# A change to a kernel

A Trainium2 kernel in raw Bass. Each change is traced through the code before it is run; then its result is given, and at the end why.

## The inputs

From the reference program:

~~~python
kernel_name = 'mk_adj_preln_d2_adj_64_eb52b3'
_drawn_inputs = setup_inputs
def setup_inputs(seed: int = 0):
    np.random.seed(seed)
    _w = jnp.asarray
    def _rec_inputs():
        import jax
        import jax.numpy as jnp
        _gk = jax.random.key(seed)
        x = -0.006082 + 1.001 * jax.random.normal(jax.random.fold_in(_gk, 1), (128, 128, 64), jnp.float32)
        _a = jax.random.bernoulli(jax.random.fold_in(_gk, 2), 0.0625, (128, 128, 128))
        _a = jnp.logical_or(_a, jnp.swapaxes(_a, -1, -2))
        _a = jnp.logical_or(_a, jnp.eye(128, dtype=bool))
        _af = _a.astype(jnp.float32)
        _af = _af * jax.random.uniform(jax.random.fold_in(_gk, 3), (128, 128, 128), jnp.float32, 0.05, 4.42607)
        adj = _af
        return x, adj
    x, adj = _rec_inputs()
    def _L0_gnn_setup():
        import jax, jax.numpy as jnp
        import numpy as np
        key = jax.random.key(seed)
        ks = jax.random.split(key, 6)
        B, N, F, H, O = (2, 512, 64, 192, 64)
        x = jax.random.normal(ks[0], (B, N, F), dtype=jnp.float32)
        adj = jax.random.normal(ks[1], (B, N, N), dtype=jnp.float32)
        W1 = jax.random.normal(ks[2], (2 * F, H), dtype=jnp.float32) * (1.0 / np.sqrt(2 * F))
        b1 = jax.random.normal(ks[3], (H,), dtype=jnp.float32) * 0.02
        W2 = jax.random.normal(ks[4], (H, O), dtype=jnp.float32) * (1.0 / np.sqrt(H))
        b2 = jax.random.normal(ks[5], (O,), dtype=jnp.float32) * 0.02
        return {'x': x, 'adj': adj, 'W1': W1, 'b1': b1, 'W2': W2, 'b2': b2}
    _L0_gnn_all = _L0_gnn_setup()
    _L0_gnn_in = {k: v for k, v in _L0_gnn_all.items() if k in ('W1', 'b1', 'W2', 'b2', )}
    del _L0_gnn_all
    def _L1_gnn_setup():
        import jax, jax.numpy as jnp
        import numpy as np
        B, N, F_IN, F_OUT = (32, 2048, 64, 64)
        key = jax.random.key(seed)
        k1, k2, k3 = jax.random.split(key, 3)
        vertices = jax.random.normal(k1, (B, N, F_IN), dtype=jnp.float32)
        g_mat = jax.random.uniform(k2, (B, N, N), dtype=jnp.float32)
        W = jax.random.normal(k3, (F_OUT, F_IN), dtype=jnp.float32) * (1.0 / np.sqrt(F_IN))
        return {'vertices': vertices, 'g_mat': g_mat, 'W': W}
    _L1_gnn_all = _L1_gnn_setup()
    _L1_gnn_in = {k: v for k, v in _L1_gnn_all.items() if k in ('W', )}
    del _L1_gnn_all
    return {
        "x": x,
        "adj": adj,
        "L0_gnn_W1": _L0_gnn_in["W1"],
        "L0_gnn_b1": _L0_gnn_in["b1"],
        "L0_gnn_W2": _L0_gnn_in["W2"],
        "L0_gnn_b2": _L0_gnn_in["b2"],
        "L1_gnn_W": _L1_gnn_in["W"],
    }
def setup_inputs(seed=0):
    import zlib
    import numpy as np
    out = dict(_drawn_inputs(seed))
    spreads = {}
    factors = {}
    for name, (base, spread) in spreads.items():
        noise = np.random.default_rng([zlib.crc32(name.encode()), seed]).standard_normal(out[name].shape)
        drawn = base * np.exp(spread * noise) if base else spread * noise
        out[name] = jnp.asarray(drawn.astype(out[name].dtype))
    for name, factor in factors.items():
        out[name] = (out[name] * factor).astype(out[name].dtype)
    return out
~~~

## The kernel

This version passes the check below. Parts that the changes do not touch are left out, as marked.

~~~python
from contextlib import ExitStack
import concourse.bass as bass
from concourse import mybir
F32 = mybir.dt.float32
F16 = mybir.dt.float16
I32 = mybir.dt.int32
ALU = mybir.AluOpType
ACT = mybir.ActivationFunctionType
AX_X = mybir.AxisListType.X
EPS = 1e-5
SLOTS = 4
BANKS = 2
PER_BANK = SLOTS // BANKS
ROW_SLOTS = 3
RING = 3
REGULAR = 4
CHUNKS = REGULAR + 1
COVERED = REGULAR * SLOTS
PARTS = 8
GROUP = 2
QUAD = 4
HOT_RING = 6
BODY = 12
STORE = 4
def gnn_kernel(nc, x, adjT, W1a, W1b, b1, W2, b2, W3T, CONSTS, out):
    N, B, F = x.shape
    H = W1a.shape[1]
    O = W2.shape[1]
    H2 = H - N
    ROW = PER_BANK * H
    PER_PART = B // PARTS
    QUADS = PER_PART // QUAD
    GROUPS = PARTS // GROUP
    LOOPED = (N - COVERED) // SLOTS
    RECIPROCAL = 4096 // (2 * ROW_SLOTS) + 1
    assert N == 128 and 2 * F == N and B == N and F == O and N < H <= 256 and ROW <= 512 and 2 * H + 2 * O <= 512 and 4 * N <= 512
    assert BODY % 2 == 0 and CHUNKS * BODY % RING == 0 and REGULAR * BODY // 2 % HOT_RING == 0 and HOT_RING == REGULAR + 2 and ROW_SLOTS <= SLOTS and PER_BANK * H <= 512 and QUADS + 2 <= RING * BANKS
    with ExitStack() as ctx:
        def sb(name, shape, dt=F32):
            return ctx.enter_context(nc.sbuf_tensor(name, shape, dt))
        def sem(name):
            return ctx.enter_context(nc.semaphore(name))
        x_all = sb("x_all", [N, B, F])
        adj_all = sb("adj_all", [N, B, N])
        mask_all = sb("mask_all", [N, B, N], F16)
        code_kj = mask_all
        code_jk = sb("code_jk", [N, B, N], F16)
        w_parts = sb("w_parts", [N, 2, 3 * H], F16)
        w2a = sb("w2a", [N, O])
        w2b = sb("w2b", [H2, O])
        w3t = sb("w3t", [F, O])
        b2_rows = sb("b2_rows", [N, O])
        consts = sb("consts", [N, 3, N])
        before, ident, count = consts[:, 0, :], consts[:, 1, :], consts[:, 2, :]
        loop_codes = sb("loop_codes", [N, SLOTS])
        to_scale = sb("to_scale", [N, 4])
        to_scale_i = to_scale[:, :].bitcast(I32)
        ones_row = sb("ones_row", [1, N])
        ident_h = sb("ident_h", [N, N], F16)
        count_h = sb("count_h", [N, N], F16)
        ones_h = sb("ones_h", [N, N], F16)
        count_off = sb("count_off", [1, N], F16)
        ones = sb("ones", [N, N])
        half_power = sb("half_power", [N, 1])
        rstd1 = sb("rstd1", [N, B])
        shift1 = sb("shift1", [N, B])
        deg = sb("deg", [N, B])
        all_fit = sb("all_fit", [1, 1])
        any_loops = sb("any_loops", [1, 1], I32)
        loops = sb("loops", [1, 2, B], I32)
        first_row = sb("first_row", [N, B])
        end_row = sb("end_row", [N, B])
        first_code = sb("first_code", [N, B], F16)
        spare = sb("spare", [N, B])
# ... lines 75 to 77 left out
        P = sb("P", [N, 2, H])
        PQ = sb("PQ", [N, 2, 2, 2 * H], F16)
# ... lines 80 to 88 left out
        owned = scratch[:, 15 * B:16 * B]
        upto = scratch[:, 16 * B:17 * B]
        w_pq = scratch[:, 6 * B:6 * B + 3 * H]
        w1b = scratch[:, 19 * B:19 * B + H]
        coder = scratch[:, 21 * B:22 * B].bitcast(F16)[:, 0:N]
        mom = sb("mom", [N, 4, B])
        onehot_row = sb("onehot_row", [N, SLOTS, N], F16)
        from_first = sb("from_first", [N, N], F16)
        owner = sb("owner", [N, 2, N], F16)
        ownerT = sb("ownerT", [N, 2, N])
        code_row = sb("code_row", [N, N], F16)
        start = sb("start", [N, PER_BANK, H])
        acc = sb("acc", [N, 2, BANKS, ROW])
        relu_row = sb("relu_row", [N, ROW_SLOTS, H])
        sums_T = sb("sums_T", [N, 3, N])
        hmT, aggT = sums_T[:, 0:2, :], sums_T[0:F, 2, :]
        bias = sb("bias", [N, F])
        stats2 = sb("stats2", [N, 6])
        mv = sb("mv", [N, 2, 2])
        ve2 = sb("ve2", [N, 1])
        neg2 = sb("neg2", [N, 2])
        rstd2 = sb("rstd2", [N, 2])
        shift2 = sb("shift2", [N, 2])
        h2 = sb("h2", [N, 2, F])
        ring = ctx.enter_context(nc.psum_tensor("ring", [N, RING, BANKS, 512], F32))
        prep = ctx.enter_context(nc.psum_tensor("prep", [N, 512], F32))
        post = ctx.enter_context(nc.psum_tensor("post", [N, 512], F32))
        slots = [ring[:, k, :, :].rearrange("p a (s w) -> p a s w", s=PER_BANK)[:, :, :, 0:H] for k in range(RING)]
# ... lines 117 to 119 left out
        pq_ps, out1_ps, out2_ps = prep[:, 0:2 * H], prep[:, 2 * H:2 * H + O], prep[:, 2 * H + O:2 * H + 2 * O]
        sums_T_ps = post[:, 0:3 * N].rearrange("p (k n) -> p k n", k=3)
        h1T_ps = post[:, 3 * N:4 * N]
        code_row_ps, ownerT_ps = post[:, 0:N], post[:, N:2 * N]
# ... lines 124 to 128 left out
        weights_ready = sem("weights_ready")
# ... lines 130 to 160 left out
        rows_summed = sem("rows_summed")
        rows_ready = sem("rows_ready")
        onehot_row_ready = sem("onehot_row_ready")
        seeded = sem("seeded")
        gathered = sem("gathered")
        summed = sem("summed")
        relu_row_ready = sem("relu_row_ready")
        onehot_loop_ready = sem("onehot_loop_ready")
        loop_codes_ready = sem("loop_codes_ready")
        loop_seeded = sem("loop_seeded")
        loop_gathered = sem("loop_gathered")
        loop_summed = sem("loop_summed")
        half_ready = sem("half_ready")
        hm_ready = sem("hm_ready")
        half_row_ready = sem("half_row_ready")
        hm_row_ready = sem("hm_row_ready")
        sums_T_ready = sem("sums_T_ready")
        bias_ready = sem("bias_ready")
        xb_ready = sem("xb_ready")
        x1_ready = sem("x1_ready")
        stats2_ready = sem("stats2_ready")
        mv_ready = sem("mv_ready")
        ve2_ready = sem("ve2_ready")
        rstd2_ready = sem("rstd2_ready")
        neg2_ready = sem("neg2_ready")
        norm2_ready = sem("norm2_ready")
# ... lines 187 to 189 left out
        HOT_AT = ((0, 1, 2, 4), (1, 2, 3, 4))
        HEAD, TAIL = 3, 4
        LATE = PARTS - 1
        def lead(step, lo=-HEAD, hi=0):
            for b in range(lo, hi):
                step(b, b % BODY)
        def load_any(eng):
            eng.wait_ge(any_loops_ready, 1)
            return eng.snap(eng.value_load(any_loops[0:1, 0:1], min_val=0, max_val=1))
# ... lines 199 to 213 left out
        def exists(b):
            return not isinstance(b, int) or 0 <= b < B
        def place(u, i):
            return (CHUNKS * u + i) % RING
        def hot_place(pair, i):
            return (REGULAR * pair + i) % HOT_RING
        def load(eng, which, b):
            return eng.value_load(loops[0:1, which, bass.ds(b, 1)], min_val=0,
                                  max_val=LOOPED * (1 if which else B))
# ... lines 223 to 225 left out
        def wait_apart(eng, semaphore, value):
            if not isinstance(value, int):
                eng.reg_mov(until[eng.engine], value)
                eng.wait_ge(weights_ready, 1)
                value = until[eng.engine]
            eng.wait_ge(semaphore, value)
        block = ctx.enter_context(nc.Block())
        @block.sync
        def _(sp):
            sp.dma_start(consts[:, :, :], CONSTS).then_inc(consts_in, 16)
            for g in range(PARTS):
                b = slice(g * PER_PART, (g + 1) * PER_PART)
                sp.dma_start(adj_all[:, b, :], adjT[:, b, :]).then_inc(adj_in[g], 16)
                sp.dma_start(x_all[:, b, :], x[:, b, :]).then_inc(x_in[g], 16)
            with sp.Fori(0, B // STORE) as t:
                sp.wait_ge(y_ready, t * STORE + STORE)
                b = bass.ds(t * STORE, STORE)
                sp.dma_start(out[:, b, :], x_all[:, b, :]).then_inc(stored, 16)
            sp.wait_ge(stored, 16 * B // STORE)
        @block.tensor
        def _(pe):
            def codes(g):
                pe.wait_ge(mask_ready, g + 1)
                for q in range(QUADS):
                    quad = g * QUADS + q
                    later = not isinstance(g, int) or g > 0
                    if later:
                        pe.wait_ge(code_kj_ready, quad - QUADS + 1)
                    nc.tensor.matmul(bank[q], coder, mask_all[:, bass.ds(QUAD * quad, QUAD), :], start=True, stop=True)
                    if q >= 2 or later:
                        if isinstance(g, int) and quad - 2 >= LATE * QUADS:
                            pe.wait_ge(late_codes_ready, quad - 2 - LATE * QUADS + 1)
                        else:
                            pe.wait_ge(code_jk_ready, quad - 2 + 1)
                    for i in range(QUAD):
                        mask = mask_all[:, QUAD * quad + i, :]
                        last = nc.tensor.matmul(bank[QUADS + q % 2][:, i * N:(i + 1) * N], mask, coder, start=True, stop=True)
                    last.then_inc(codes_summed, 1)
# ... lines 264 to 266 left out
            nc.tensor.matmul(post[0:1, 0:N], to_scale[:, 0:1], ident, start=True,
                             stop=True).then_inc(largest_seen, 1)
            pe.wait_ge(largest_ready, 2)
            nc.tensor.matmul(post[:, N:N + 1], ones_row[:, :], to_scale[0:1, 1:2], start=True, stop=True).then_inc(largest_seen, 1)
            with pe.Fori(2, LATE) as g:
                codes(g)
            pe.wait_ge(weights_ready, 2)
            def slot(to, s):
                return slots[to][:, s // PER_BANK, s % PER_BANK, :]
            def gather(dst, parts, hot):
                for s, to in enumerate(dst):
                    for part in range(2):
                        last = nc.tensor.matmul(to, hot(s), parts[:, part, H:2 * H], start=False, stop=(part == 1),
                                                skip_group_check=True)
                return last
            def step(b, u, looped=False):
                main = exists(b)
                parts = PQ[:, u % 2]
                for i in range(CHUNKS):
                    if main:
                        if i == 0:
                            pe.wait_ge(pq_ready, b + 1)
                        if i < REGULAR:
                            if u % 2 == 0:
                                pe.wait_ge(onehot_ready, b * (REGULAR // 2) + i + 1)
                            dst = [slot(place(u, i), s) for s in range(SLOTS)]
                            hot = lambda s: onehot[:, hot_place(u // 2, i), s, u % 2, :]
                            pe.wait_ge(seeded, b * REGULAR + i + 1)
                        else:
                            pe.wait_ge(p_part_ready, b + 1)
                            pe.wait_ge(summed, b * REGULAR + 2)
                            dst = [row_slots[place(u, i)][:, s, :] for s in range(ROW_SLOTS)]
                            for bank_ in range(BANKS):
# ... lines 300 to 304 left out
                            pe.wait_ge(onehot_row_ready, b + 1)
                            hot = lambda s: onehot_row[:, s, :]
                        gather(dst, parts, hot).then_inc(gathered, 1)
                    if i == 0 and main:
                        pe.wait_ge(owner_ready, b + 1)
                        if exists(b - 2):
                            pe.wait_ge(sums_T_ready, b - 1)
                        else:
                            pe.wait_ge(h1T_ready, b + 2)
                        own = owner[:, u % 2, :]
                        nc.tensor.matmul(code_row_ps, code_jk[:, b, :], own, start=True, stop=False)
                        nc.tensor.matmul(code_row_ps, first_code[:, bass.ds(b, 1)].broadcast_to([N, N]), own, start=False, stop=False)
                        nc.tensor.matmul(code_row_ps, ones_h[0:1, :], count_off[:, :], start=False, stop=True)
                        nc.tensor.matmul(ownerT_ps, own, ident_h[:, :], start=True, stop=True).then_inc(rows_summed, 1)
                    if i == 1:
                        if exists(b - 5):
                            pe.wait_ge(y_ready, b - 4)
                        elif exists(b - 3):
                            pe.wait_ge(x1_ready, b - 2)
                        elif exists(b):
                            pe.wait_ge(pq_ready, b + 1)
                        if exists(b + 1):
                            pe.wait_ge(h1T_ready, b + 2)
                            for part in range(2):
                                nc.tensor.matmul(pq_ps, h1T[:, :], w_parts[:, part, 0:2 * H], start=(part == 0), stop=False,
                                                 skip_group_check=True)
                            last = nc.tensor.matmul(pq_ps[:, 0:H], ones_h[:, :], w_parts[:, 0, 2 * H:3 * H], start=False, stop=True,
                                                    skip_group_check=True)
                        if exists(b - 2):
                            pe.wait_ge(sums_T_ready, b - 1)
                            nc.tensor.matmul(out1_ps, hmT[:, 0, :], w2a[:, :], start=True, stop=False)
                            last = nc.tensor.matmul(out1_ps, hmT[0:H2, 1, :], w2b[:, :], start=False, stop=True)
                        if exists(b - 4):
                            pe.wait_ge(sums_T_ready, b - 1)
                            last = nc.tensor.matmul(out2_ps, aggT[:, :], w3t[:, :], start=True, stop=True)
                        if exists(b + 1) or exists(b - 2) or exists(b - 4):
                            last.then_inc(mixed, 1)
                    if i == 3:
                        if main:
                            pe.wait_ge(rows_ready, b + 1)
                        if exists(b + 2):
                            pe.wait_ge(h1_split, b + 3)
                            last = nc.tensor.matmul(h1T_ps, h1_parts[:, u % 2, :, :], ident_h[:, :], start=True, stop=True)
                        if exists(b - 1):
                            pe.wait_ge(hm_ready, b)
                            pe.wait_ge(hm_row_ready, b)
                            hm, hm_row = acc[:, (u + 1) % 2, 0, :], relu_row[:, :, :].rearrange("p s h -> p (s h)")
                            for k, h in enumerate((slice(0, N), slice(N, 2 * N))):
                                nc.tensor.matmul(sums_T_ps[:, k, :], hm[:, h], ident, start=True, stop=False)
                                last = nc.tensor.matmul(sums_T_ps[:, k, :], hm_row[:, h], ownerT[:, (u + 1) % 2, :], start=False, stop=True)
                        if exists(b - 3):
                            pe.wait_ge(h2_ready, b - 2)
                            last = nc.tensor.matmul(sums_T_ps[:, 2, :], h2[:, :, :], adj_all[:, b - 3, :], start=True, stop=True)
                        if exists(b + 2) or exists(b - 1) or exists(b - 3):
                            last.then_inc(transposed, 1)
                if main and looped:
                    first, n = load(nc.tensor, 0, b), load(nc.tensor, 1, b)
                    with nc.tensor.If(n > 0):
                        with nc.tensor.Fori(0, n) as k:
                            pe.wait_ge(onehot_loop_ready, first + k + 1)
                            pe.wait_ge(loop_seeded, first + k + 1)
                            gather([slot(place(u, CHUNKS), s) for s in range(SLOTS)], parts, lambda s: onehot_row[:, s, :]).then_inc(loop_gathered, 1)
            lead(step, hi=-1)
            codes(LATE)
# ... lines 369 to 372 left out
            nc.tensor.matmul(tables[:, 0, :], ones[:, :], rows, start=True, stop=True)
            nc.tensor.matmul(tables[:, 1, :], rows, ones[:, :], start=True, stop=True).then_inc(rows_summed, 1)
            def write_ring(banks):
                for k in banks:
                    last = nc.tensor.matmul(bank[k], ident_h[:, :], code_jk[:, 0:QUAD, :], start=True, stop=True)
                return last
# ... lines 379 to 382 left out
            nc.tensor.matmul(tables[:, 2, :], upto, owned, start=True, stop=True)
            nc.tensor.matmul(tables[:, 3, :], too_many, before, start=True, stop=True).then_inc(owned_sums, 1)
            write_ring(range(QUADS, RING * BANKS - 1))
            some = load_any(nc.tensor)
            pe.wait_ge(tables_ready, 1)
            write_ring([RING * BANKS - 1]).then_inc(ring_ready, 1)
            graphs(nc.tensor, step, some)
        @block.scalar
        def _(act):
            with nc.allow_non_contiguous_dma("small weights"):
                for dst, src in ((w_pq[0:F, 0:H], W1a), (w_pq[F:2 * F, 0:H], W1a), (w1b[0:F], W1b), (w1b[F:2 * F], W1b),
                                 (w_pq[:, 2 * H:3 * H], b1.partition_broadcast(N))):
                    act.dma_start(dst, src).then_inc(first_weights_in, 16)
                for dst, src in ((w2a[:, :], W2[0:N, :]), (w2b[:, :], W2[N:H, :]), (w3t[:, :], W3T),
                                 (b2_rows[:, :], b2.partition_broadcast(N))):
                    act.dma_start(dst, src).then_inc(weights_in, 16)
            def codes(g):
                for q in range(QUADS):
                    quad = g * QUADS + q
                    b = bass.ds(QUAD * quad, QUAD)
                    wait_apart(act, codes_summed, quad + 1)
                    nc.scalar.copy(code_kj[:, b, :], bank[q].rearrange("p (b j) -> p b j", b=QUAD)).then_inc(code_kj_ready, 1)
                    if not isinstance(g, int) or g < LATE:
                        nc.scalar.copy(code_jk[:, b, :], bank[QUADS + q % 2].rearrange("p (b k) -> p b k", b=QUAD)).then_inc(code_jk_ready, 1)
            def seed(to, src):
                return nc.scalar.copy(slots[to], src.unsqueeze(1).unsqueeze(1).broadcast_to([N, BANKS, PER_BANK, H]))
            def start_sums(b):
                nc.scalar.activation(start[:, 0, :], pq_ps[:, 0:H], ACT.Relu, scale=spare[:, bass.ds(b, 1)]).then_inc(start_ready, 1)
            def step(b, u, looped=False):
                main = exists(b)
                for i in range(CHUNKS):
                    if main and i < REGULAR:
                        if i == 0:
                            act.wait_ge(p_ready, b + 1)
                        if i in (0, 1) and exists(b - 1):
                            act.wait_ge(summed, b * REGULAR - 1 + i)
                        if i == 2 and exists(b - 1):
                            act.wait_ge(relu_row_ready, b)
                        if i == 3:
                            act.wait_ge(summed, b * REGULAR + 1)
                        seed(place(u, i), P[:, u % 2, :]).then_inc(seeded, 1)
                    if i == 0 and exists(b + 1):
# ... lines 425 to 428 left out
                    if i == 0 and (exists(b - 2) or exists(b - 4)):
# ... lines 430 to 432 left out
                        parts = slice(0 if exists(b - 2) else 2, 3 if exists(b - 4) else 2)
                        nc.scalar.copy(sums_T[:, parts, :], sums_T_ps[:, parts, :]).then_inc(sums_T_ready, 1)
                    if i == 1 and exists(b - 1):
                        act.wait_ge(gathered, b * CHUNKS)
                        if exists(b - 2):
                            act.wait_ge(transposed, b + 2)
                        nc.scalar.activation(relu_row[:, :, :], row_slots[place(u, -1)], ACT.Relu).then_inc(relu_row_ready, 1)
                    if i == 1 and main:
                        act.wait_ge(rows_summed, b + 2)
# ... lines 442 to 444 left out
                        if exists(b - 2):
                            act.wait_ge(transposed, b + 2)
                        nc.scalar.copy(ownerT[:, u % 2, :], ownerT_ps).then_inc(rows_ready, 1)
                    if i == 3 and exists(b + 1):
                        act.wait_ge(mixed, b + 2)
# ... lines 450 to 469 left out
                if main and looped:
                    first, n = load(nc.scalar, 0, b), load(nc.scalar, 1, b)
                    with nc.scalar.If(n > 0):
                        act.wait_ge(summed, b * REGULAR + 3)
                        with nc.scalar.Fori(0, n) as k:
                            wait_apart(act, loop_summed, first + k + 1)
                            seed(place(u, CHUNKS), P[:, u % 2, :]).then_inc(loop_seeded, 1)
                        wait_apart(act, loop_summed, first + n + 1)
                        act.reg_mov(until[act.engine], first + n)
            codes(0)
# ... lines 480 to 496 left out
        @block.vector
        def _(dve):
            done = [0]
            def chain(ins):
                done[0] += 1
                ins.then_inc(dve_step, 1)
                dve.wait_ge(dve_step, done[0])
            nc.vector.memset(ones[:, :], 1.0)
            nc.vector.memset(ones_row[:, :], 1.0)
            nc.vector.memset(half_power[:, :], -0.5)
            nc.vector.memset(ones_h[:, :], 1.0)
            nc.vector.memset(h2[:, 1, :], 0.0)
            nc.vector.memset(start[:, :, :], 0.0).then_inc(loop_summed, 1)
            dve.wait_ge(consts_in, 16)
            nc.vector.tensor_tensor(upto, before, ident, ALU.add)
            nc.vector.scalar_tensor_tensor(coder, before, 2.0, ident, ALU.mult, ALU.add)
            nc.vector.tensor_scalar(count_h[:, :], count, 1.0, None, ALU.mult)
            nc.vector.tensor_scalar(count_off[:, :], count[0:1, :], -2.0 * ROW_SLOTS, None, ALU.mult)
            nc.vector.tensor_scalar(ident_h[:, :], ident, 1.0, None, ALU.mult).then_inc(weights_ready, 1)
            def mask(g):
                b = slice(g * PER_PART, (g + 1) * PER_PART)
                dve.wait_ge(adj_in[g], 16)
                nc.vector.tensor_scalar(mask_all[:, b, :], adj_all[:, b, :], 0.0, None, ALU.is_gt).then_inc(mask_ready, 1)
            def scale():
                dve.wait_ge(first_weights_in, 16 * 5)
                nc.vector.tensor_scalar(w_pq[:, H:2 * H], w1b, -1.0, None, ALU.mult)
                chain(nc.vector.tensor_tensor(w_pq[:, 0:H], w_pq[:, 0:H], w1b, ALU.add))
                nc.vector.tensor_reduce(to_scale[:, 0:1], w_pq[:, :], AX_X, ALU.max, apply_absolute_value=True).then_inc(largest_ready, 1)
                dve.wait_ge(largest_seen, 1)
                nc.vector.tensor_reduce(to_scale[0:1, 1:2], post[0:1, 0:N], AX_X, ALU.max).then_inc(largest_ready, 1)
                dve.wait_ge(largest_seen, 2)
                chain(nc.vector.tensor_copy(to_scale[:, 2:3], post[:, N:N + 1]))
# ... lines 529 to 534 left out
                chain(nc.vector.scalar_tensor_tensor(w_parts[:, 1, :], w_pq[:, :], to_scale[:, 2:3], w_parts[:, 0, :], ALU.mult,
                                                     ALU.subtract))
                nc.vector.tensor_copy(w_parts[F:2 * F, 0, 2 * H:3 * H], w_parts[F:2 * F, 1, 2 * H:3 * H]).then_inc(weights_ready, 1)
            def late_codes(g):
                for q in range(QUADS):
                    b = slice((g * QUADS + q) * QUAD, (g * QUADS + q + 1) * QUAD)
                    dve.wait_ge(codes_summed, g * QUADS + q + 1)
                    nc.vector.tensor_copy(code_jk[:, b, :], bank[QUADS + q % 2].rearrange("p (b k) -> p b k", b=QUAD)).then_inc(late_codes_ready, 1)
            def second_part(b, u):
                nc.vector.tensor_tensor(PQ[:, u % 2, 1, H:2 * H], pq_ps[:, H:2 * H], PQ[:, u % 2, 0, H:2 * H],
                                        ALU.subtract).then_inc(pq_ready, 1)
            m_even, m_odd, s_even, s_odd = (stats1[:, :, k] for k in (1, 4, 2, 5))
            for g in range(PARTS):
# ... lines 548 to 557 left out
                    scale()
                dve.wait_ge(stats1_ready, g // GROUP + 1)
                b = slice((g - GROUP + 1) * PER_PART, (g + 1) * PER_PART)
                nc.vector.tensor_tensor(mom[:, 0, b], m_even[:, b], m_odd[:, b], ALU.add)
                nc.vector.tensor_tensor(mom[:, 1, b], m_even[:, b], m_odd[:, b], ALU.subtract)
                chain(nc.vector.tensor_tensor(mom[:, 2, b], s_even[:, b], s_odd[:, b], ALU.add))
                nc.vector.tensor_scalar(mom[:, 0, b], mom[:, 0, b], -0.5, None, ALU.mult)
                nc.vector.tensor_scalar(mom[:, 2, b], mom[:, 2, b], 1.0 / F**3, EPS / F**2, ALU.mult, ALU.add)
                chain(nc.vector.scalar_tensor_tensor(mom[:, 3, b], mom[:, 1, b], 0.25 / F**2, mom[:, 1, b], ALU.mult, ALU.mult))
                nc.vector.tensor_tensor(mom[:, 3, b], mom[:, 3, b], mom[:, 2, b], ALU.add).then_inc(moments_ready, 1)
            dve.wait_ge(weights_in, 16 * 4)
            nc.vector.tensor_scalar(w2a[:, :], w2a[:, :], to_scale[:, 3:4], None, ALU.mult)
            nc.vector.tensor_scalar(w2b[:, :], w2b[:, :], to_scale[0:H2, 3:4], None, ALU.mult).then_inc(weights_ready, 1)
            late_codes(PARTS - 1)
            dve.wait_ge(code_jk_ready, LATE * QUADS)
            dve.wait_ge(late_codes_ready, (PARTS - LATE) * QUADS)
            chain(nc.vector.tensor_scalar(rows_i, code_jk[:, :, N - 1], float(1 + 2 * (ROW_SLOTS - 1 - COVERED)), float(RECIPROCAL),
                                          ALU.add, ALU.mult))
            chain(nc.vector.tensor_scalar(rows_i, rows_i, 12, None, ALU.arith_shift_right))
            nc.vector.tensor_scalar(rows, rows_i, 0.0, None, ALU.max).then_inc(rows_counted, 1)
            chain(nc.vector.tensor_scalar(edges_i, code_jk[:, :, N - 1], 1.0, None, ALU.add))
            chain(nc.vector.tensor_scalar(edges_i, edges_i, 1, None, ALU.arith_shift_right))
            chain(nc.vector.tensor_copy(deg[:, :], edges_i))
            dve.wait_ge(p_ready, 1)
            second_part(0, 0)
# ... lines 583 to 585 left out
            nc.vector.tensor_scalar(too_many, tables[:, 1, :], float(N), None, ALU.is_gt)
            nc.vector.tensor_tensor(owned, rows, fits, ALU.mult).then_inc(owned_ready, 1)
            dve.wait_ge(owned_ready, 1)
            chain(nc.vector.tensor_reduce(all_fit[:, :], fits[0:1, :], AX_X, ALU.min))
            nc.vector.tensor_scalar(any_loops[:, :], all_fit[:, :], -1.0, 1.0, ALU.mult, ALU.add).then_inc(any_loops_ready, 1)
            chain(nc.vector.scalar_tensor_tensor(spare[:, :], owned, -float(ROW_SLOTS), deg[:, :], ALU.mult, ALU.add))
            chain(nc.vector.scalar_tensor_tensor(spare[:, :], fits, float(SLOTS * LOOPED), spare[:, :], ALU.mult, ALU.add))
# ... lines 593 to 597 left out
            chain(nc.vector.tensor_tensor(first_row[:, :], tables[:, 2, :], owned, ALU.subtract))
            nc.vector.tensor_scalar(first_code[:, :], first_row[:, :], 2.0 * ROW_SLOTS, None, ALU.mult).then_inc(tables_ready, 1)
            dve.wait_ge(tables_ready, 1)
            def hot(b, u, i, s):
                return nc.vector.tensor_scalar(onehot[:, hot_place(u // 2, i), s, :, :], code_kj[:, bass.ds(b, 2), :],
                                               2.0 * (SLOTS * i + s) + 1.0, None, ALU.is_equal)
            def prepare(b, u, i):
                if i in HOT_AT[u % 2] and exists(b - u % 2 + 2):
                    k = u % 2 * REGULAR + HOT_AT[u % 2].index(i)
                    for s in range(2):
                        last = hot(b - u % 2 + 2, u - u % 2 + 2, k // 2, k % 2 * 2 + s)
                        if k % 2 * 2 + s == SLOTS - 1:
                            last.then_inc(onehot_ready, 1)
            def consume(u, to, first):
                sums = acc[:, u % 2].rearrange("p a (s h) -> p a s h", h=H)
                so_far = start[:, :, :].unsqueeze(1).broadcast_to([N, BANKS, PER_BANK, H]) if first else sums
                return nc.vector.scalar_tensor_tensor(sums, slots[to], 0.0, so_far, ALU.max, ALU.subtract if first else ALU.add)
            def step(b, u, looped=False):
                main = exists(b)
                at = bass.ds(b + 1, 1)
                for i in range(CHUNKS):
# ... lines 619 to 635 left out
                    if i == 0 and exists(b + 1):
                        if main:
                            dve.wait_ge(owner_ready, b + 1)
                        nc.vector.tensor_scalar(from_first[:, :], count_h[:, :], first_row[:, at], None, ALU.is_ge).then_inc(from_ready, 1)
                    if i == 1 and exists(b + 1):
                        dve.wait_ge(from_ready, b + 2)
                        nc.vector.scalar_tensor_tensor(owner[:, (u + 1) % 2, :], count_h[:, :], end_row[:, at], from_first[:, :], ALU.is_lt,
                                                       ALU.mult).then_inc(owner_ready, 1)
                    if i == 2 and main:
                        dve.wait_ge(rows_ready, b + 1)
                        for s in range(ROW_SLOTS):
                            last = nc.vector.tensor_scalar(onehot_row[:, s, :], code_row[:, :], 2.0 * (COVERED + s) + 1.0, None,
                                                           ALU.is_equal)
                        last.then_inc(onehot_row_ready, 1)
                    if i == 3 and exists(b - 2):
                        dve.wait_ge(xb_ready, b - 1)
                        dve.wait_ge(mixed, b + 2)
                        if exists(b + 1):
                            dve.wait_ge(start_ready, b + 2)
                        nc.vector.tensor_tensor(x_all[:, b - 2, :], x_all[:, b - 2, :], out1_ps, ALU.add).then_inc(x1_ready, 1)
                    if i == 4 and exists(b - 4):
                        dve.wait_ge(mixed, b + 2)
                        nc.vector.tensor_tensor(x_all[:, b - 4, :], x_all[:, b - 4, :], out2_ps, ALU.add).then_inc(y_ready, 1)
                    if i == REGULAR:
                        prepare(b, u, i)
# ... lines 661 to 663 left out
                if main and looped:
                    first, n = load(nc.vector, 0, b), load(nc.vector, 1, b)
                    with nc.vector.If(n > 0):
                        with nc.vector.Fori(0, n) as k:
                            edges = bass.ds(k * SLOTS + COVERED, SLOTS)
                            wait_apart(dve, summed, b * REGULAR + REGULAR)
                            dve.wait_ge(gathered, b * CHUNKS + CHUNKS)
                            nc.vector.tensor_scalar(loop_codes[:, :], count_h[:, edges], 2.0, 1.0, ALU.mult,
                                                    ALU.add).then_inc(loop_codes_ready, 1)
                            wait_apart(dve, loop_codes_ready, first + k + 1)
                            for s in range(SLOTS):
                                last = nc.vector.tensor_scalar(onehot_row[:, s, :], code_kj[:, b, :],
                                                               loop_codes[:, s:s + 1], None, ALU.is_equal)
                            last.then_inc(onehot_loop_ready, 1)
                            dve.wait_ge(loop_summed, first + k + 1)
                            dve.wait_ge(loop_gathered, first + k + 1)
                            consume(u, place(u, CHUNKS), False).then_inc(loop_summed, 1)
            lead(step)
            graphs(nc.vector, step, load_any(nc.vector))
        @block.gpsimd
        def _(pool):
            def step(b, u, looped=False):
                if exists(b - 1):
                    if looped:
                        pool.wait_ge(loop_summed, load(nc.gpsimd, 0, b - 1) + load(nc.gpsimd, 1, b - 1) + 1)
                    pool.wait_ge(summed, b * REGULAR)
                    half = acc[:, (u + 1) % 2, 0, :]
                    nc.gpsimd.tensor_tensor(half, half, acc[:, (u + 1) % 2, 1, :], ALU.add).then_inc(half_ready, 1)
                    pool.wait_ge(half_ready, b)
                    nc.gpsimd.tensor_tensor(half[:, 0:H], half[:, 0:H], half[:, H:2 * H], ALU.add).then_inc(hm_ready, 1)
                if exists(b - 1):
                    pool.wait_ge(relu_row_ready, b)
                    sums = relu_row[:, 0, :]
                    for s in range(1, ROW_SLOTS):
                        last = nc.gpsimd.tensor_tensor(sums, sums, relu_row[:, s, :], ALU.add)
                        if s < ROW_SLOTS - 1:
                            last.then_inc(half_row_ready, 1)
                            pool.wait_ge(half_row_ready, (b - 1) * (ROW_SLOTS - 2) + s)
                    last.then_inc(hm_row_ready, 1)
                if exists(b - 3):
                    k = (u + 1) % 2
                    wait_apart(pool, mv_ready, b - 2)
                    nc.gpsimd.tensor_scalar(ve2[:, :], mv[:, k, 1:2], EPS, None, ALU.add).then_inc(ve2_ready, 1)
                    nc.gpsimd.tensor_scalar(neg2[:, k:k + 1], mv[:, k, 0:1], -1.0, None, ALU.mult).then_inc(neg2_ready, 1)
                    pool.wait_ge(ve2_ready, b - 2)
                    if exists(b - 4):
                        pool.wait_ge(norm2_ready, b - 3)
                    if exists(b - 5):
                        pool.wait_ge(h2_ready, b - 4)
                    nc.gpsimd.tensor_tensor(rstd2[:, k:k + 1], ve2[:, :], half_power[:, :], ALU.pow).then_inc(rstd2_ready, 1)
                    pool.wait_ge(neg2_ready, b - 2)
                    pool.wait_ge(rstd2_ready, b - 2)
                    nc.gpsimd.tensor_tensor(shift2[:, k:k + 1], neg2[:, k:k + 1], rstd2[:, k:k + 1], ALU.mult).then_inc(norm2_ready, 1)
                if exists(b + 1):
                    pool.wait_ge(p_ready, b + 2)
                    nc.gpsimd.tensor_tensor(PQ[:, (u + 1) % 2, 1, 0:H], P[:, (u + 1) % 2, :], PQ[:, (u + 1) % 2, 0, 0:H],
                                            ALU.subtract).then_inc(p_part_ready, 1)
                if exists(b - 1):
                    wait_apart(pool, h1_ready, b)
                    if exists(b - 2):
                        pool.wait_ge(xb_ready, b - 1)
                    nc.gpsimd.tensor_tensor(bias[:, :], b2_rows[:, :], deg[:, bass.ds(b - 1, 1)].broadcast_to([N, F]),
                                            ALU.mult).then_inc(bias_ready, 1)
                    wait_apart(pool, bias_ready, b)
                    nc.gpsimd.tensor_tensor(x_all[:, b - 1, :], x_all[:, b - 1, :], bias[:, :], ALU.add).then_inc(xb_ready, 1)
                if exists(b + 3):
                    if exists(b + 1):
                        pool.wait_ge(transposed, b + 2)
                    wait_apart(pool, h1_ready, b + 4)
                    nc.gpsimd.tensor_scalar(h1_parts[:, (u + 1) % 2, 0, :], h1[:, (u + 1) % 2, :], 1.0, None, ALU.mult).then_inc(h1_part_ready, 1)
                    pool.wait_ge(h1_part_ready, b + 4)
                    nc.gpsimd.tensor_tensor(h1_parts[:, (u + 1) % 2, 1, :], h1[:, (u + 1) % 2, :], h1_parts[:, (u + 1) % 2, 0, :],
                                            ALU.subtract).then_inc(h1_split, 1)
            for g in range(GROUPS):
                b = slice(g * GROUP * PER_PART, (g + 1) * GROUP * PER_PART)
                pool.wait_ge(moments_ready, g + 1)
                nc.gpsimd.tensor_tensor(rstd1[:, b], mom[:, 3, b], half_power[:, :].broadcast_to([N, GROUP * PER_PART]),
                                        ALU.pow).then_inc(pool_step, 1)
                pool.wait_ge(pool_step, g + 1)
                nc.gpsimd.tensor_tensor(shift1[:, b], mom[:, 0, b], rstd1[:, b], ALU.mult).then_inc(norm1_ready, 1)
                if g > 0 and g < GROUPS - 1:
                    lead(step, lo=g - 1 - HEAD, hi=g - HEAD)
# ... lines 746 to 750 left out
def kernel(x, adj, L0_gnn_W1, L0_gnn_b1, L0_gnn_W2, L0_gnn_b2, L1_gnn_W):
# ... lines 752 to 754 left out
    F = x.shape[2]
    N = x.shape[1]
# ... lines 757 to 769 left out
    args = [nc.dram_tensor(n + "_dram", a.shape, mybir.dt.from_np(a.dtype), kind="ExternalInput").ap()
            for n, a in arrays.items()]
    out = nc.dram_tensor("out_dram", arrays["x_nbf"].shape, F32, kind="ExternalOutput").ap()
# ... lines 773 to 776 left out
~~~

## The check

Each version is built for the chip and then run in the instruction-level simulator with its race detector on. The run must end, and the outputs must be finite and agree with the reference within bounds. A version can fail by a data race, a semaphore race, a deadlock, NaN or inf, wrong values, a read of memory that it has not written, or a refusal by the build. The simulator fills memory that was never written with NaN and refuses most reads of bytes that still belong to an earlier tile.

## Change 1, to the kernel above

~~~diff
--- before.py
+++ after.py
@@ -47,8 +47,8 @@
         code_jk = sb("code_jk", [N, B, N], F16)
         w_parts = sb("w_parts", [N, 2, 3 * H], F16)
         w2a = sb("w2a", [N, O])
-        w2b = sb("w2b", [H2, O])
-        w3t = sb("w3t", [F, O])
+        w2b = sb("w2b", [N, O])
+        w3t = sb("w3t", [N, O])
         b2_rows = sb("b2_rows", [N, O])
         consts = sb("consts", [N, 3, N])
         before, ident, count = consts[:, 0, :], consts[:, 1, :], consts[:, 2, :]
@@ -59,7 +59,7 @@
         ident_h = sb("ident_h", [N, N], F16)
         count_h = sb("count_h", [N, N], F16)
         ones_h = sb("ones_h", [N, N], F16)
-        count_off = sb("count_off", [1, N], F16)
+        count_off = sb("count_off", [N, N], F16)
         ones = sb("ones", [N, N])
         half_power = sb("half_power", [N, 1])
         rstd1 = sb("rstd1", [N, B])
@@ -98,10 +98,11 @@
         ownerT = sb("ownerT", [N, 2, N])
         code_row = sb("code_row", [N, N], F16)
         start = sb("start", [N, PER_BANK, H])
-        acc = sb("acc", [N, 2, BANKS, ROW])
+        acc_space = sb("acc", [N, 2, BANKS * ROW + N - H2])
+        acc = acc_space[:, :, 0:BANKS * ROW].rearrange("p g (a w) -> p g a w", a=BANKS)
         relu_row = sb("relu_row", [N, ROW_SLOTS, H])
         sums_T = sb("sums_T", [N, 3, N])
-        hmT, aggT = sums_T[:, 0:2, :], sums_T[0:F, 2, :]
+        hmT, aggT = sums_T[:, 0:2, :], sums_T[:, 2, :]
         bias = sb("bias", [N, F])
         stats2 = sb("stats2", [N, 6])
         mv = sb("mv", [N, 2, 2])
@@ -170,8 +171,6 @@
         loop_seeded = sem("loop_seeded")
         loop_gathered = sem("loop_gathered")
         loop_summed = sem("loop_summed")
-        half_ready = sem("half_ready")
-        hm_ready = sem("hm_ready")
         half_row_ready = sem("half_row_ready")
         hm_row_ready = sem("hm_row_ready")
         sums_T_ready = sem("sums_T_ready")
@@ -314,7 +313,7 @@
                         own = owner[:, u % 2, :]
                         nc.tensor.matmul(code_row_ps, code_jk[:, b, :], own, start=True, stop=False)
                         nc.tensor.matmul(code_row_ps, first_code[:, bass.ds(b, 1)].broadcast_to([N, N]), own, start=False, stop=False)
-                        nc.tensor.matmul(code_row_ps, ones_h[0:1, :], count_off[:, :], start=False, stop=True)
+                        nc.tensor.matmul(code_row_ps, ones_h[:, :], count_off[:, :], start=False, stop=True)
                         nc.tensor.matmul(ownerT_ps, own, ident_h[:, :], start=True, stop=True).then_inc(rows_summed, 1)
                     if i == 1:
                         if exists(b - 5):
@@ -333,7 +332,7 @@
                         if exists(b - 2):
                             pe.wait_ge(sums_T_ready, b - 1)
                             nc.tensor.matmul(out1_ps, hmT[:, 0, :], w2a[:, :], start=True, stop=False)
-                            last = nc.tensor.matmul(out1_ps, hmT[0:H2, 1, :], w2b[:, :], start=False, stop=True)
+                            last = nc.tensor.matmul(out1_ps, hmT[:, 1, :], w2b[:, :], start=False, stop=True)
                         if exists(b - 4):
                             pe.wait_ge(sums_T_ready, b - 1)
                             last = nc.tensor.matmul(out2_ps, aggT[:, :], w3t[:, :], start=True, stop=True)
@@ -346,12 +345,16 @@
                             pe.wait_ge(h1_split, b + 3)
                             last = nc.tensor.matmul(h1T_ps, h1_parts[:, u % 2, :, :], ident_h[:, :], start=True, stop=True)
                         if exists(b - 1):
-                            pe.wait_ge(hm_ready, b)
+                            if looped:
+                                pe.wait_ge(loop_summed, load(nc.tensor, 0, b - 1) + load(nc.tensor, 1, b - 1) + 1)
+                            pe.wait_ge(summed, b * REGULAR)
                             pe.wait_ge(hm_row_ready, b)
-                            hm, hm_row = acc[:, (u + 1) % 2, 0, :], relu_row[:, :, :].rearrange("p s h -> p (s h)")
-                            for k, h in enumerate((slice(0, N), slice(N, 2 * N))):
-                                nc.tensor.matmul(sums_T_ps[:, k, :], hm[:, h], ident, start=True, stop=False)
-                                last = nc.tensor.matmul(sums_T_ps[:, k, :], hm_row[:, h], ownerT[:, (u + 1) % 2, :], start=False, stop=True)
+                            hm_row = relu_row[:, :, :].rearrange("p s h -> p (s h)")
+                            for k in range(2):
+                                for s in range(SLOTS):
+                                    hm = acc_space[:, (u + 1) % 2, s * H + k * N:s * H + (k + 1) * N]
+                                    nc.tensor.matmul(sums_T_ps[:, k, :], hm, ident, start=(s == 0), stop=False, is_transpose=True)
+                                last = nc.tensor.matmul(sums_T_ps[:, k, :], hm_row[:, k * N:(k + 1) * N], ownerT[:, (u + 1) % 2, :], start=False, stop=True)
                         if exists(b - 3):
                             pe.wait_ge(h2_ready, b - 2)
                             last = nc.tensor.matmul(sums_T_ps[:, 2, :], h2[:, :, :], adj_all[:, b - 3, :], start=True, stop=True)
@@ -393,7 +396,7 @@
                 for dst, src in ((w_pq[0:F, 0:H], W1a), (w_pq[F:2 * F, 0:H], W1a), (w1b[0:F], W1b), (w1b[F:2 * F], W1b),
                                  (w_pq[:, 2 * H:3 * H], b1.partition_broadcast(N))):
                     act.dma_start(dst, src).then_inc(first_weights_in, 16)
-                for dst, src in ((w2a[:, :], W2[0:N, :]), (w2b[:, :], W2[N:H, :]), (w3t[:, :], W3T),
+                for dst, src in ((w2a[:, :], W2[0:N, :]), (w2b[0:H2, :], W2[N:H, :]), (w3t[0:F, :], W3T),
                                  (b2_rows[:, :], b2.partition_broadcast(N))):
                     act.dma_start(dst, src).then_inc(weights_in, 16)
             def codes(g):
@@ -506,12 +509,16 @@
             nc.vector.memset(half_power[:, :], -0.5)
             nc.vector.memset(ones_h[:, :], 1.0)
             nc.vector.memset(h2[:, 1, :], 0.0)
+            nc.vector.memset(w2b[H2:N, :], 0.0)
+            nc.vector.memset(w3t[F:N, :], 0.0)
+            nc.vector.memset(count_off[:, :], 0.0)
+            nc.vector.memset(acc_space[:, :, BANKS * ROW:], 0.0)
             nc.vector.memset(start[:, :, :], 0.0).then_inc(loop_summed, 1)
             dve.wait_ge(consts_in, 16)
             nc.vector.tensor_tensor(upto, before, ident, ALU.add)
             nc.vector.scalar_tensor_tensor(coder, before, 2.0, ident, ALU.mult, ALU.add)
             nc.vector.tensor_scalar(count_h[:, :], count, 1.0, None, ALU.mult)
-            nc.vector.tensor_scalar(count_off[:, :], count[0:1, :], -2.0 * ROW_SLOTS, None, ALU.mult)
+            nc.vector.tensor_scalar(count_off[0:1, :], count[0:1, :], -2.0 * ROW_SLOTS, None, ALU.mult)
             nc.vector.tensor_scalar(ident_h[:, :], ident, 1.0, None, ALU.mult).then_inc(weights_ready, 1)
             def mask(g):
                 b = slice(g * PER_PART, (g + 1) * PER_PART)
@@ -567,7 +574,7 @@
                 nc.vector.tensor_tensor(mom[:, 3, b], mom[:, 3, b], mom[:, 2, b], ALU.add).then_inc(moments_ready, 1)
             dve.wait_ge(weights_in, 16 * 4)
             nc.vector.tensor_scalar(w2a[:, :], w2a[:, :], to_scale[:, 3:4], None, ALU.mult)
-            nc.vector.tensor_scalar(w2b[:, :], w2b[:, :], to_scale[0:H2, 3:4], None, ALU.mult).then_inc(weights_ready, 1)
+            nc.vector.tensor_scalar(w2b[0:H2, :], w2b[0:H2, :], to_scale[0:H2, 3:4], None, ALU.mult).then_inc(weights_ready, 1)
             late_codes(PARTS - 1)
             dve.wait_ge(code_jk_ready, LATE * QUADS)
             dve.wait_ge(late_codes_ready, (PARTS - LATE) * QUADS)
@@ -684,14 +691,6 @@
         def _(pool):
             def step(b, u, looped=False):
                 if exists(b - 1):
-                    if looped:
-                        pool.wait_ge(loop_summed, load(nc.gpsimd, 0, b - 1) + load(nc.gpsimd, 1, b - 1) + 1)
-                    pool.wait_ge(summed, b * REGULAR)
-                    half = acc[:, (u + 1) % 2, 0, :]
-                    nc.gpsimd.tensor_tensor(half, half, acc[:, (u + 1) % 2, 1, :], ALU.add).then_inc(half_ready, 1)
-                    pool.wait_ge(half_ready, b)
-                    nc.gpsimd.tensor_tensor(half[:, 0:H], half[:, 0:H], half[:, H:2 * H], ALU.add).then_inc(hm_ready, 1)
-                if exists(b - 1):
                     pool.wait_ge(relu_row_ready, b)
                     sums = relu_row[:, 0, :]
                     for s in range(1, ROW_SLOTS):
~~~

### Trace

1. The hunks in order.
 - `w2b` and `w3t` grow to N partitions.
 - `count_off` grows from one partition to N.
 - `acc` becomes a view of `acc_space`, [128, 2, 832]; `aggT` covers all 128 partitions.
 - `half_ready` and `hm_ready` go.
 - PE: the `count_off` matmul contracts 128 rows, and the `w2b` and `w3t` products do too. The four slots of `acc_space` go through `is_transpose=True` matmuls into `sums_T_ps` (bank `post`), behind `loop_summed` and `summed`.
 - Act: the DMA destinations become `w2b[0:H2, :]` and `w3t[0:F, :]`.
 - DVE: four new memsets; the `count_off` write is confined to row 0; the `w2b` scaling is confined to rows 0:64.
 - Pool: both additions that folded `acc` go.

2. Shapes. H = 192, N = 128, H2 = 64, ROW = 384, so BANKS * ROW = 768 and the row of `acc_space` is 832. Slot s starts at s * 192. For k = 0, s = 0 the slice is 0:128; for k = 1, s = 1 it is 320:448; for k = 1, s = 3 it is 704:832, exactly the end. The last 64 columns come from `memset(acc_space[:, :, BANKS * ROW:], 0.0)`. Bank 0 holds slots 0 and 1, bank 1 holds slots 2 and 3, so the flat view agrees with `consume`. SBUF growth is 512 bytes for `acc_space`, and none per partition for the tensors that only gain partitions.

3. Can rows 64:128 of the second transpose spoil `out1_ps`? They hold the next slot's first 64 columns, finite, and for s = 3 zeros. The row term contributes `hm_row[:, 128:256]`, written by `relu_row`. These meet `w2b[64:128]`, set to zero on DVE, so the product gains nothing. The memset and the DMA touch disjoint partitions, and `weights_ready` at 2 or more lies after the memset on DVE.

4. `aggT` rows 64:128: `h2[:, :, :]` supplies 128 columns, whose second 64 are zero by `memset(h2[:, 1, :], 0.0)`. The copy into `sums_T[:, parts, :]` covers all partitions, and `w3t[F:N, :]` is zero. The values are right and all the bytes have a writer.

5. The transposes. `hm` is fp32 stationary, `ident` is fp32 moving, the output is fp32 PSUM. The Trainium skill's PSUM page says that transposes of 1- and 2-byte elements never accumulate, while an fp32 transpose did set the written bits. These are 4-byte, so the warning does not reach them. For k = 0: s = 0 starts, s = 1, 2, 3 add, then the `hm_row` product adds with `stop=True`; k = 1 starts only after that. The zero region clears bits over the bank, but the k = 0 group is already finished. Whether the fp32 transpose adds exactly like a matmul is not stated outright; a small residue of doubt stays.

6. Does PE see finished sums? For b = 1, `pe.wait_ge(summed, b * REGULAR)` waits for 4, the consumes of graph 0; for b = 2 it is 8; for b = 128 it is 512. Pool had used the same thresholds. In the looped form PE also waits for `loop_summed` at first + n + 1, with the initial increment of 1 from the `start` memset counted. The loop of graph b-1 needs only PE's gathers at the end of step b-1, already issued, so no cycle forms.

7. Is `acc` overwritten too early? Graph b's first consume writes the half that PE read in step b-1. A `gathered` increment of step b follows those matmuls, and matmuls complete in program order. The wait inside the DVE step falls in left-out lines (step); the half had a PE reader under the same schedule before, so the needed distance is unchanged. No printed wait still names `hm_ready` or `half_ready`.

8. `count_off`. The matmul takes `ones_h[:, :]` against 128 rows, so rows 1:128 must be zero and row 0 must be -6 times count. The writers are, on DVE:
 `nc.vector.memset(count_off[:, :], 0.0)`
 and later
 `nc.vector.tensor_scalar(count_off[0:1, :], count[0:1, :], ...)`.
 Both write row 0. What orders the second after the first has completed? Between them stand the `acc_space` memset, the `start` memset with `.then_inc(loop_summed, 1)`, `dve.wait_ge(consts_in, 16)`, `upto`, `coder` and `count_h`. The one wait is on a DMA semaphore, whose count says nothing of the memset. `loop_summed` is not waited on here, and no `chain` is used.

9. Does the engine's queue order close it? The PSUM page describes a strict queue, yet the Vector page says that the drain is not a data-visibility fence and does not make a same-engine read-after-write safe. Its measurements concern read-after-write, and one intervening DVE operation removed the stale read; write-after-write is not measured. On silicon five operations stand between, so wrong bytes are unlikely. The race detector, however, judges orderings by semaphores.

10. How does the printed code treat such pairs? Before `from_first` is rewritten, DVE waits for its own `owner_ready`, a write after a read on one engine. Before `bias` is rewritten, Pool waits for `xb_ready`. `spare`, `rows_i` and `mom` are all rewritten behind `chain`. In the printed lines no overlapping pair on DVE is left without a completion wait, while the `count_off` pair has none. This supports, without proving, that the detector holds same-engine overlaps to a semaphore.

11. The other memsets. `h2`, `w2b`, `w3t` and the tail of `acc_space` are not overlapped by a later DVE write without a wait: the `w2b` scaling touches rows 0:64 and the memset rows 64:128, and `acc` stops at column 768. Start partition 64 is a quadrant start.

12. Weighing. Arithmetic, bounds, zero padding and the cross-engine waits hold. What remains is the unordered double write of `count_off` row 0 on DVE, met in the first instructions, and the lesser doubt over accumulating fp32 transposes. The forecast is that the race detector reports the `count_off` pair, with a sizeable chance that it accepts queue order for two writes and the version passes.

Verdict before the run: it fails with a data race (chance of passing: 45 in 100).

### Result

The version failed with a data race.

~~~text
RaceCondition: Single-core race (core 0)
WRITE(count_off) without proper synchronization with prior op WRITE(count_off) which is DVE instruction #8, but this WRITE is only synchronized with DVE instructions through #0.
Prior Instruction I-24014 : DVE Memset out=[dt.uint32@count_off_set:[[64, 128], [1, 64]]] mode=Const constant=0 
Current Instruction I-24021 : DVE TensorScalarPtr out=[dt.float16@count_off_set:[[128, 1], [1, 128]]] in=[dt.float32@consts_set+256:[[384, 1], [1, 128]], -6] op0=AluOpType.mult reverse0=False op1=AluOpType.bypass reverse1=False apply_transpose=False is_tensor_scalar_addr=False is_scalar_tensor_tensor=False is_tensor_tensor_scan=False negate_second_output=False 
~~~

## Trying a fix

Step 8 found it: the message's prior write, DVE instruction #8, is the `count_off` memset over 128 partitions, and the current write is the row-0 multiply by -6, synchronized only through #0. A repair can make DVE wait for that memset's completion; `chain` supplies this.

~~~diff
--- before.py
+++ after.py
@@ -512,5 +512,5 @@
             nc.vector.memset(w2b[H2:N, :], 0.0)
             nc.vector.memset(w3t[F:N, :], 0.0)
-            nc.vector.memset(count_off[:, :], 0.0)
+            chain(nc.vector.memset(count_off[:, :], 0.0))
             nc.vector.memset(acc_space[:, :, BANKS * ROW:], 0.0)
             nc.vector.memset(start[:, :, :], 0.0).then_inc(loop_summed, 1)
~~~

The memset raises `dve_step` to 1 and DVE waits for 1 before the row-0 multiply, so the pair is ordered. Later `chain` calls count on from `done[0]`, so their thresholds shift together; a left-out wait on a fixed `dve_step` count would be upset, which is unlikely. The other padding memsets have no such overlap. The larger risk is a fault hidden so far: whether fp32 transposes with `start=False` accumulate in the simulator. Chance of passing: 75 in 100.

The patched version passed the check.

The pass confirms that waiting for the memset's completion cures the race, and that accumulating fp32 transposes hold in the simulator; the patched version was not run on a chip. The whole change stays. Calling a fixed wait on `dve_step` unlikely was a guess at left-out lines; the pass shows that no such wait was upset.

## Why change 1 failed

For the race detector, two overlapping DVE writes to SBUF need a wait that covers the first one's completion, or that of a later DVE instruction, or an explicit drain. The message shows that program order does not count here, and the `mom` lines, which pass, show the case of the later instruction. The rule is not one for every engine: the matmuls into `code_row_ps` overlap in PSUM with no wait between them, and they pass. In the passing kernel `count_off` had one row and one writer, so nothing could overlap.

Chip harm is unclear. The Trainium skill's Vector page measures stale same-engine reads and says that one intervening operation removed them; here five DVE operations stand between the two writes.

The trace in hindsight. The forecast was right, and step 8 decided it by listing what stands between the two writes and finding no wait on the memset's completion. Step 10 inferred the checker's rule from the kernel's habits, a guess that the message confirms for these two DVE writes. The doubt in steps 5 and 12 about accumulating fp32 transposes is settled for the simulator by the patched version, which keeps them; for a chip it stays open. Step 7 leaned on left-out lines of step; the patched version keeps those accesses and passes.

To carry over. When a tensor is widened and its zero fill on DVE overlaps a later DVE write, check that a wait that covers the completion of the fill, or of a later instruction of the same engine (as `chain` on `mom[:, 2, b]` covers `mom[:, 0, b]`), or an explicit drain, stands between the two writes, or that a single instruction writes the whole tensor.
